# A change to a kernel

A Trainium2 kernel in raw Bass. Each change is traced through the code before it is run; then its result is given, and at the end why.

## The inputs

The reference program's inputs, by name, type and shape:

~~~text
L0_attn_hidden_states: float32 [4, 512, 256]
L0_attn_in_proj_w: float32 [1344, 256]
L0_attn_conv_w: float32 [768, 4]
L0_attn_conv_b: float32 [768]
L0_attn_dt_bias: float32 [64]
L0_attn_A_log: float32 [64]
L0_attn_D: float32 [64]
L0_attn_norm_w: float32 [512]
L0_attn_out_proj_w: float32 [256, 512]
L0_ffn_w_gate_up: float32 [2048, 256]
L0_ffn_w_proj: float32 [256, 1024]
~~~

## The kernel

This version passes the check below. Parts that the changes do not touch are left out, as marked.

~~~python
from contextlib import ExitStack
import numpy as np
import concourse.bass as bass
from concourse import mybir
F32 = mybir.dt.float32
F16 = mybir.dt.float16
BF16 = mybir.dt.bfloat16
ALU = mybir.AluOpType
ACT = mybir.ActivationFunctionType
P = 128
BATCH, SEQ, DM = 4, 512, 256
TPB = SEQ // P
TILES = BATCH * TPB
DIN, HEADS, STATE, TAPS = 512, 64, 128, 4
HD = DIN // HEADS
CONV = DIN + 2 * STATE
NCH = CONV // P
CB, CC = NCH - 2, NCH - 1
PROJ = DIN + CONV + HEADS
KT = DM // P
HID = 4 * DM
HALVES = HID // 512
HT = HID // P
GROUP = 64
EPS = 1e-5
EPS32 = float(np.finfo(np.float32).eps)
SIZES = [64, 32, 16, 8, 4, 2, 1]
LV = len(SIZES)
NSEG = LV + 1
SEG_END, SEG_START = LV - 1, LV
E_ALL, E_ONE = NSEG, NSEG + 1
XS2 = 2.0 ** 11
HS2 = 2.0 ** 10
# ... lines 34 to 36 left out
NQ = KT * 2 * HALVES + HT // 2
QR = 4
ITEMS = [[("level", l) for l in range(LV)] + [("off", 0)] * (i > 0) + [("state", 0)] * (i < TPB - 1)
         for i in range(TPB)]
FLAT = [(i, kind, l) for i in range(TPB) for kind, l in ITEMS[i]]
POOL_PRE = {1, 3, 5}
N_ITEMS = len(FLAT)
def is_pre(kind, l):
    return kind == "state" or (kind == "level" and l < LV - 1)
def on_pool(kind, l):
    return kind == "level" and l in POOL_PRE
FIRST_OF = [sum(len(x) for x in ITEMS[:i]) for i in range(TPB + 1)]
PRE_AT = [sum(is_pre(k, l) for _, k, l in FLAT[:n]) for n in range(N_ITEMS + 1)]
PREP_AT = [sum(is_pre(k, l) and on_pool(k, l) for _, k, l in FLAT[:n]) for n in range(N_ITEMS + 1)]
PREV_AT = [PRE_AT[n] - PREP_AT[n] for n in range(N_ITEMS + 1)]
POST_AT = [sum(k != "state" for _, k, _ in FLAT[:n]) for n in range(N_ITEMS + 1)]
ST_AT = [sum(k == "state" for _, k, _ in FLAT[:n]) for n in range(N_ITEMS + 1)]
ITEM_OF_PRE = [n for n in range(N_ITEMS) if is_pre(FLAT[n][1], FLAT[n][2])]
# ... lines 55 to 61 stand in the diff
    seg, blk = [], []
    for s in SIZES[:-1]:
        even = (r // s) % 2 == 0
        same = k // s == r // s
# ... lines 66 to 71 left out
def build(nc, x_in, wi_in, wo_in, wf_in, cw_in, cb_in, dtb_in, alog_in, d_in, nw_in, const_in, out):
    with ExitStack() as ctx:
        def sb(name, shape, dt=F32):
            return ctx.enter_context(nc.sbuf_tensor(name, shape, dt))
        def sem(name):
            return ctx.enter_context(nc.semaphore(name))
        bank = [ctx.enter_context(nc.psum_tensor(f"bank{i}", [P, 512], F32)) for i in range(8)]
        GB, UB = bank[0], bank[1]
        SCAN = [bank[2], bank[3]]
        TB = [bank[4], bank[5]]
        MB, OB = bank[6], bank[7]
        wi = sb("wi", [P, KT, PROJ])
        wo = sb("wo", [P, DIN // P, DM])
        wq = sb("wq", [P, NQ, 512], BF16)
        groups = sb("groups", [P, P], BF16)
# ... lines 87 to 94 left out
        ident = cst[:, 0:P]
# ... lines 96 to 99 left out
        xall = sb("xall", [P, TILES, DM])
# ... lines 101 to 105 left out
        xnT = sb("xnT", [P, KT, SEQ])
        xhi = sb("xhi", [P, KT, BATCH * SEQ], F16)
        xlo = sb("xlo", [P, KT, BATCH * SEQ], F16)
        sgate = sb("sgate", [P, 2 * TPB, DIN])
# ... lines 110 to 112 left out
        xcT = sb("xcT", [P, NCH, SEQ])
        xnat = sb("xnat", [P, TPB, DIN])
# ... lines 115 to 123 left out
        expo = sb("expo", [P, 2, NSEG + 2, HEADS])
# ... lines 125 to 128 left out
        src = sb("src", [P, XR, DIN])
        res = sb("res", [P, TR, DIN])
        yacc = sb("yacc", [P, 2, DIN])
        state = sb("state", [P, DIN])
        sdec = sb("sdec", [P, DIN])
        hg = sb("hg", [P, DIN])
        hgT = sb("hgT", [P, DIN])
        sqjunk = sb("sqjunk", [P, DIN])
        hgss = sb("hgss", [P, 1])
        hgv = sb("hgv", [P, 1])
        hgr = sb("hgr", [P, 2])
        tf = sb("tf", [P, 2, 512])
        fa = sb("fa", [P, 512])
        hh = sb("hh", [P, 2, HID])
        h, hn = hh[:, 0, :], hh[:, 1, :]
        hss = sb("hss", [P, 1])
        hv = sb("hv", [P, 1])
        hr = sb("hr", [P, 1])
# ... lines 147 to 155 stand in the diff
        sout = sb("sout", [P, 2, DM])
        mout = sb("mout", [P, DM])
        names = """x0_in xr_in wi_in wo_in wf_in small_in const_in
            groups_set mhalf_set aexp aneg_set convw_half wo_scaled
# ... lines 160 to 173 left out
        def heads(ap):
            return ap.rearrange("p (h q) -> p h q", q=HD)
        def spread(ap):
            return ap.unsqueeze(2).to_broadcast([P, HEADS, HD])
        def tile_of(t):
            return t if isinstance(t, int) else bass.ds(t, 1)
        def at_tile(buf, t):
            return buf[:, t, :] if isinstance(t, int) else buf[:, bass.ds(t, 1), :].rearrange("p o n -> p (o n)")
# ... lines 182 to 211 left out
        def _(pe):
            mm = nc.tensor.matmul
            def front_a(bb):
                pe.wait_ge(s["ln_xn"], bb * TPB + TPB)
                for k in range(KT):
                    for i in range(TPB):
                        last = nc.tensor.transpose(TB[k][:, P * i:P * (i + 1)], xn[:, i, P * k:P * (k + 1)], ident)
                    last.then_inc(s["xnT_ps"], 1)
                pe.wait_ge(s["xnT_sb"], bb * KT + KT)
                for i in range(TPB):
                    for k in range(KT):
                        last = mm(MB[:, HEADS * i:HEADS * (i + 1)], xnT[:, k, P * i:P * (i + 1)],
# ... lines 224 to 257 stand in the diff
                    last = mm(MB[:, HEADS * k:HEADS * (k + 1)], segm(k), at_tile(da_all, t), start=True, stop=True)
                last.then_inc(s["seg_ps"], 1)
                mm(OB[:, 0:P], xcT[:, CB, P * i:P * (i + 1)], xcT[:, CC, P * i:P * (i + 1)], start=True, stop=True)
                mm(OB[:, P:P + HEADS], ones, at_tile(da_all, t), start=True, stop=True).then_inc(s["g_ps"], 1)
                nc.tensor.transpose(TB[1][:, 0:P], xcT[:, CB, P * i:P * (i + 1)], ident).then_inc(s["bnat_ps"], 1)
# ... lines 263 to 273 left out
            def scan_item(b, n):
# ... lines 275 to 293 left out
                        pe.wait_ge(s["g_masked"], b * TPB + i + 1)
                    lhs = gmask[:, i % 2, l, :]
                elif kind == "off":
                    lhs = xcT[:, CC, P * i:P * (i + 1)]
# ... lines 298 to 308 stand in the diff
                        last = nc.tensor.transpose(TB[g][:, P * j:P * (j + 1)], hn[:, P * c:P * (c + 1)], ident)
                    last.then_inc(s["hT_ps"], 1)
                if i < TPB - 1:
                    pe.wait_ge(s["g_masked"], t + 2)
# ... lines 313 to 315 left out
                for g in range(2):
                    pe.wait_ge(s["hlo_sb"], 2 * t + g + 1)
                    for c in range(4 * g, 4 * g + 4):
                        for half in (hhiT, hloT):
                            last = mm(OB[:, 0:DM], half[:, P * c:P * (c + 1)],
                                      wq[:, KT * 2 * HALVES + c // 2, DM * (c % 2):DM * (c % 2 + 1)],
# ... lines 322 to 349 stand in the diff
                        pe.wait_ge(s["gate_silu"], (b + 1) * TPB + TPB)
                    elif i == 3 and more:
                        pe.wait_ge(s["conv_d"], (b + 1) * NCH + NCH - 2)
# ... lines 353 to 403 stand in the diff
            sequence(BATCH - 1, False)
        @block.scalar
        def _(act):
            def run(out_ap, in_ap, func, name, **kw):
                nc.scalar.activation(out_ap, in_ap, func, **kw).then_inc(s[name], 1)
            def front_a(bb):
                for k in range(KT):
                    act.wait_ge(s["xnT_ps"], bb * KT + k + 1)
                    run(xnT[:, k, :], TB[k][:], ACT.Copy, "xnT_sb")
# ... lines 413 to 424 stand in the diff
                    act.wait_ge(s["conv_out"], bb * NCH + c - 1)
                run(ca[:, c % 2, :], bank[c % 2][:], ACT.Identity, "conv_a",
                    scale=convw[:, c, 3:4], bias=convb[:, c:c + 1])
                run(cb[:, c % 2, 1:SEQ], bank[c % 2][:, 0:SEQ - 1], ACT.Copy, "conv_b", scale=convw[:, c, 2:3])
# ... lines 429 to 448 stand in the diff
                run(expo[:, i % 2, 0:NSEG, :], MB[:].rearrange("p (k h) -> p k h", h=HEADS), ACT.Exp, "exp_done")
                act.wait_ge(s["g_ps"], t + 1)
                run(expo[:, i % 2, E_ALL, :], OB[:, P:P + HEADS], ACT.Exp, "exp_done")
# ... lines 452 to 507 stand in the diff
        @block.gpsimd
        def _(pool):
            tt = nc.gpsimd.tensor_tensor
            def rsqrt(v, r, n_var, n_rstd, count):
                pool.wait_ge(s[n_var], count)
                tt(r, v, mhalf[:, 0:v.shape[1]], ALU.pow).then_inc(s[n_rstd], 1)
            def front_a(bb):
                rsqrt(vareps[:], rstd[:], "ln_vareps", "ln_rstd", bb + 1)
# ... lines 516 to 524 stand in the diff
                if l == min(POOL_PRE):
                    pool.wait_ge(s["xdt_sb"], b * TPB + i + 1)
                    pool.wait_ge(s["exp_done"], (b * TPB + i) * 3 + 1)
                if m >= XR:
# ... lines 529 to 540 stand in the diff
                       ALU.mult).then_inc(s["y_init"], 1)
                    pool.wait_ge(s["y_init"], t + 1)
                    pres = [n for n in range(lo, hi) if is_pre(*FLAT[n][1:]) and on_pool(*FLAT[n][1:])]
                    if pres:
                        pre(b, pres.pop(0))
                    for n in range(lo, hi):
                        kind = FLAT[n][1]
                        if pres and pres[0] <= n + 2:
                            pre(b, pres.pop(0))
                        if kind == "state":
                            if i > 0:
                                pool.wait_ge(s["exp_done"], t * 3 + 2)
# ... lines 553 to 586 stand in the diff
                    tt(wpos[:, j, :], wpos[:, j, :], wscale[:, j, :], ALU.mult).then_inc(s["q_hat"], 1)
            pool.wait_ge(s["xr_in"], 16)
            with pool.Fori(0, BATCH - 1) as b:
                sequence(b, True)
            sequence(BATCH - 1, False)
        @block.vector
        def _(dve):
            v = nc.vector
            stt = v.scalar_tensor_tensor
            def front_a(bb):
# ... lines 597 to 616 left out
            def front_dt(bb):
# ... lines 618 to 637 left out
                for k in (4, 3, 2, 1):
                    chain(stt(dacc[:], dacc[:], LOG1P[k], dw[:], ALU.add, ALU.mult))
                chain(stt(dacc[:], dacc[:], LOG1P[0], dz[:], ALU.add, ALU.mult))
# ... lines 641 to 651 stand in the diff
                    sh = TAPS - 1 - tap
                    stt(ca[:, c % 2, sh:SEQ], bank[c % 2][:, 0:SEQ - sh], convw[:, c, tap:tap + 1],
                        ca[:, c % 2, sh:SEQ], ALU.mult, ALU.add).then_inc(s[name], 1)
                    if j == 0:
                        dve.wait_ge(s["conv_c"], bb * NCH + c + 1)
# ... lines 657 to 673 stand in the diff
                v.tensor_tensor(heads(xdt[:, i % 2, :]), heads(xnat[:, i, :]), spread(at_tile(dt_all, t)),
                                ALU.mult).then_inc(s["xdt_sb"], 1)
                dve.wait_ge(s["exp_done"], t * 3 + 2)
                stt(gjunk, OB[:, 0:P], 1.0, ident, ALU.mult, ALU.mult,
                    accum_out=gdiag[:, i % 2:i % 2 + 1]).then_inc(s["g_diag"], 1)
# ... lines 679 to 683 left out
            def pre(b, n):
                i, kind, l = FLAT[n]
                m = PRE_AT[n]
                e = SEG_END if kind == "state" else l
                if m >= XR:
                    dve.wait_ge(s["item_ps"], b * N_ITEMS + ITEM_OF_PRE[m - XR] + 1)
                v.tensor_tensor(heads(src[:, m % XR, :]), heads(xdt[:, i % 2, :]), spread(expo[:, i % 2, e, :]),
                                ALU.mult).then_inc(s["pre_v"], 1)
            def half(b, i, q):
                t = b * TPB + i
                dve.wait_ge(s["ffn_tanh"], t * 2 + q + 1)
# ... lines 695 to 758 stand in the diff
            dve.wait_ge(s["groups_set"], 1)
# ... lines 760 to 766 stand in the diff
            v.tensor_scalar(convw[:], convw[:], 0.5, None, ALU.mult).then_inc(s["convw_half"], 1)
# ... lines 768 to 800 stand in the diff
def kernel(**inputs):
    import concourse.bacc as _bacc
    from concourse.bass_utils import run_bass_kernel_spmd as _run
# ... lines 804 to 830 left out
~~~

## The check

Each version is built for the chip and then run in the instruction-level simulator with its race detector on. The run must end, and the outputs must be finite and agree with the reference within bounds. A version can fail by a data race, a semaphore race, a deadlock, NaN or inf, wrong values, a read of memory that it has not written, or a refusal by the build. The simulator fills memory that was never written with NaN and refuses most reads of bytes that still belong to an earlier tile.

## Change 1, to the kernel above

~~~diff
--- before.py
+++ after.py
@@ -55,7 +55,10 @@
 N_PREP, N_PREV, N_POST, N_ST = PREP_AT[-1], PREV_AT[-1], POST_AT[-1], ST_AT[-1]
 XR, TR = 3, 3
 assert PRE_AT[-1] % XR == 0 and N_ITEMS % 2 == 0
+DOWN_AFTER = 1
 GU_AFTER = 3
+MAMBA_AFTER = 4
+SIDE_AFTER = 5
 def constants():
     k = np.arange(P)[:, None]
     r = np.arange(P)[None, :]
@@ -147,9 +150,9 @@
         hhiT = sb("hhiT", [P, HID], F16)
         hloT = sb("hloT", [P, HID], F16)
         wstage = hh[:].rearrange("p a (b c) -> p (a b) c", c=512)
-        q1 = yacc[:].rearrange("p a c -> p (a c)").bitcast(BF16).rearrange("p (a b c) -> p a b c", b=2, c=512)
-        q2 = tf[:].rearrange("p a c -> p (a c)").bitcast(BF16).rearrange("p (a b c) -> p a b c", b=2, c=512)
-        wabs, wscale, wpos, wneg = q1[:, 0], q1[:, 1], q2[:, 0], q2[:, 1]
+        wabs, wscale, wpos, wneg = (
+            buf[:].rearrange("p a c -> p (a c)")[:, 0:QR * 256].bitcast(BF16).rearrange("p (b c) -> p b c", c=512)
+            for buf in (yacc, tf, src, res))
         tgate, dden, gjunk = ct, dneg, fa[:, 0:P]
         tout = sb("tout", [P, DM])
         fout = sb("fout", [P, 2, DM])
@@ -224,34 +227,26 @@
                                   wi[:, k, DIN + CONV:PROJ], start=k == 0, stop=k == KT - 1)
                 last.then_inc(s["dt_ps"], 1)
                 pe.wait_ge(s["xlo_sb"], bb * KT + KT)
-            def front_gate(bb):
-                for i in range(TPB):
-                    if i >= 2:
-                        pe.wait_ge(s["gate_silu"], bb * TPB + i - 1)
-                    for k in range(KT):
-                        last = mm(bank[i % 2][:], xnT[:, k, P * i:P * (i + 1)], wi[:, k, 0:DIN],
-                                  start=k == 0, stop=k == KT - 1)
-                    last.then_inc(s["gate_ps"], 1)
+            def front_gate(bb, i):
+                if i >= 2:
+                    pe.wait_ge(s["gate_silu"], bb * TPB + i - 1)
+                for k in range(KT):
+                    last = mm(bank[i % 2][:], xnT[:, k, P * i:P * (i + 1)], wi[:, k, 0:DIN],
+                              start=k == 0, stop=k == KT - 1)
+                last.then_inc(s["gate_ps"], 1)
             def channels(bb, c):
+                if 2 <= c < CB:
+                    pe.wait_ge(s["conv_d"], bb * NCH + c - 1)
                 for k in range(KT):
                     last = mm(bank[c % 2][:], wi[:, k, DIN + P * c:DIN + P * (c + 1)], xnT[:, k, :],
                               start=k == 0, stop=k == KT - 1)
                 last.then_inc(s["conv_ps"], 1)
-            def front_x(bb):
+            def back_x(bb, i):
+                if i >= 2:
+                    pe.wait_ge(s["xnat_sb"], bb * TPB + i - 1)
                 for c in range(NCH - 2):
-                    if c >= 2:
-                        pe.wait_ge(s["conv_d"], bb * NCH + c - 1)
-                    channels(bb, c)
-            def back(b):
-                channels(b, CB)
-                channels(b, CC)
-                pe.wait_ge(s["conv_out"], b * NCH + NCH - 2)
-                for i in range(TPB):
-                    if i >= 2:
-                        pe.wait_ge(s["xnat_sb"], b * TPB + i - 1)
-                    for c in range(NCH - 2):
-                        last = nc.tensor.transpose(TB[i % 2][:, P * c:P * (c + 1)], xcT[:, c, P * i:P * (i + 1)], ident)
-                    last.then_inc(s["xnat_ps"], 1)
+                    last = nc.tensor.transpose(TB[i % 2][:, P * c:P * (c + 1)], xcT[:, c, P * i:P * (i + 1)], ident)
+                last.then_inc(s["xnat_ps"], 1)
             def prepare(b, i):
                 t = b * TPB + i
                 for k in range(NSEG):
@@ -298,11 +293,13 @@
                 else:
                     lhs = bnat[:, i, :]
                 mm(SCAN[n % 2][:], lhs, rhs, start=True, stop=True).then_inc(s["item_ps"], 1)
-            def ffn_down(b, i):
+            def ffn_down(b, i, more):
                 t = b * TPB + i
                 pe.wait_ge(s["h_norm"], t + 1)
                 if i < TPB - 1:
                     pe.wait_ge(s["bnat_sb"], t + 2)
+                elif more:
+                    pe.wait_ge(s["xnat_sb"], t + TPB + 1)
                 for g in range(2):
                     for j in range(4):
                         c = 4 * g + j
@@ -322,28 +319,40 @@
                                       start=n == 0, stop=n == 2 * HT - 1)
                             n += 1
                 last.then_inc(s["ffn_ps"], 1)
-            def mamba_down(b, i):
+            def mamba_down(b, i, more):
                 t = b * TPB + i
                 pe.wait_ge(s["hg_sb"], t + 1)
                 for c in range(DIN // P):
                     last = nc.tensor.transpose(TB[0][:, P * c:P * (c + 1)], hg[:, P * c:P * (c + 1)], ident)
                 last.then_inc(s["hgT_ps"], 1)
                 pe.wait_ge(s["hgT_sb"], t + 1)
-                if i < TPB - 1:
+                if i < TPB - 1 or more:
                     pe.wait_ge(s["exp_done"], (t + 1) * 3 + 1)
                 else:
                     pe.wait_ge(s["mamba_out"], t)
                 for c in range(DIN // P):
                     last = mm(MB[:, 0:DM], hgT[:, P * c:P * (c + 1)], wo[:, c, :], start=c == 0, stop=c == DIN // P - 1)
                 last.then_inc(s["mamba_ps"], 1)
+            def side(bb, i, j):
+                if i == 0 and j == 0:
+                    pe.wait_ge(s["bnat_sb"], (bb - 1) * TPB + 1)
+                    pe.wait_ge(s["exp_done"], (bb - 1) * TPB * 3 + 1)
+                    front_a(bb)
+                if i > 0 and j == 0:
+                    pe.wait_ge(s["ffn_h"], ((bb - 1) * TPB + i) * 2 + 2)
+                if i == 1:
+                    front_gate(bb, j)
+                if i == 2:
+                    channels(bb, j)
+                if i == 3 and j < 2:
+                    channels(bb, CB + j)
+                if i == 3 and j >= 2:
+                    back_x(bb, 2 * (j - 2))
+                    back_x(bb, 2 * (j - 2) + 1)
             def sequence(b, more):
-                back(b)
-                pe.wait_ge(s["dt_step"], (b + 1) * 12)
-                pe.wait_ge(s["conv_out"], b * NCH + NCH)
-                pe.wait_ge(s["xnat_sb"], b * TPB + TPB)
-                prepare(b, 0)
                 for i in range(TPB):
                     t = b * TPB + i
+                    lo, hi = FIRST_OF[i], FIRST_OF[i + 1]
                     if i == 0:
                         pe.wait_ge(s["conv_d"], b * NCH + NCH)
                     elif i == 2 and more:
@@ -353,51 +362,65 @@
                     else:
                         pe.wait_ge(s["ffn_h"], t * 2)
                     gate_up(b, i, 0)
-                    for n in range(FIRST_OF[i], FIRST_OF[i + 1]):
-                        if n == FIRST_OF[i] + GU_AFTER:
+                    for n in range(lo, hi):
+                        scan_item(b, n)
+                        if n == lo + DOWN_AFTER and i > 0:
+                            ffn_down(b, i - 1, more)
+                        if n == lo + GU_AFTER:
                             gate_up(b, i, 1)
-                        scan_item(b, n)
+                        if n == lo + MAMBA_AFTER and i > 0:
+                            mamba_down(b, i - 1, more)
+                        if more and n >= lo + SIDE_AFTER and n - lo - SIDE_AFTER < 3:
+                            side(b + 1, i, n - lo - SIDE_AFTER)
+                    if more:
+                        side(b + 1, i, 3)
                     if i < TPB - 1:
                         if i == 0:
+                            pe.wait_ge(s["bnat_sb"], t + 1)
                             pe.wait_ge(s["exp_done"], t * 3 + 2)
                             pe.wait_ge(s["g_masked"], t + 1)
+                            if more:
+                                pe.wait_ge(s["dt_raw"], b + 2)
                         else:
                             pe.wait_ge(s["mamba_out"], t)
                             pe.wait_ge(s["ffn_out"], t)
-                            if i == 1 and more:
-                                pe.wait_ge(s["dt_raw"], b + 2)
                         prepare(b, i + 1)
-                    ffn_down(b, i)
-                    mamba_down(b, i)
-                    if more and i == 0:
-                        pe.wait_ge(s["mamba_out"], t + 1)
-                        front_a(b + 1)
-                    if more and i == 1:
-                        pe.wait_ge(s["ffn_h"], t * 2 + 2)
-                        front_gate(b + 1)
-                    if more and i == 2:
-                        pe.wait_ge(s["ffn_h"], t * 2 + 2)
-                        front_x(b + 1)
+                ffn_down(b, TPB - 1, more)
                 if more:
-                    pe.wait_ge(s["ffn_h"], b * 2 * TPB + 2 * TPB)
                     pe.wait_ge(s["post"], b * N_POST + N_POST)
-                    pe.wait_ge(s["mamba_out"], b * TPB + TPB)
+                    pe.wait_ge(s["mamba_out"], b * TPB + TPB - 1)
                     pe.wait_ge(s["ffn_out"], b * TPB + TPB)
+                    pe.wait_ge(s["conv_out"], (b + 2) * NCH)
+                    pe.wait_ge(s["dt_step"], (b + 2) * 12)
+                    prepare(b + 1, 0)
+                mamba_down(b, TPB - 1, more)
             pe.wait_ge(s["const_in"], 16)
             pe.wait_ge(s["wi_in"], 16)
             front_a(0)
-            front_gate(0)
+            for i in range(TPB):
+                front_gate(0, i)
             pe.wait_ge(s["gate_silu"], TPB)
-            front_x(0)
-            pe.wait_ge(s["groups_set"], 4)
-            with pe.Fori(0, NQ // 2) as r:
-                for j in range(2):
-                    pe.wait_ge(s["q_abs"], r * 2 + j + 1)
-                    mm(SCAN[j][:], groups[:], wabs[:, j, :], start=True, stop=True).then_inc(s["q_sum"], 1)
-                pe.wait_ge(s["q_scale"], r * 2 + 2)
+            for c in range(NCH):
+                if c == CB:
+                    pe.wait_ge(s["conv_d"], NCH - 2)
+                channels(0, c)
+            pe.wait_ge(s["conv_out"], NCH - 2)
+            for i in range(TPB):
+                back_x(0, i)
+            pe.wait_ge(s["groups_set"], 3)
+            with pe.Fori(0, NQ // QR) as r:
+                for j in range(QR):
+                    pe.wait_ge(s["q_abs"], r * QR + j + 1)
+                    if j >= 2:
+                        pe.wait_ge(s["q_scale"], r * QR + j - 1)
+                    mm(SCAN[j % 2][:], groups[:], wabs[:, j, :], start=True, stop=True).then_inc(s["q_sum"], 1)
+                pe.wait_ge(s["q_scale"], r * QR + QR)
+            pe.wait_ge(s["dt_raw"], 1)
+            pe.wait_ge(s["xnat_sb"], TPB)
+            pe.wait_ge(s["conv_out"], NCH)
+            pe.wait_ge(s["dt_step"], 12)
+            prepare(0, 0)
             pe.wait_ge(s["q_done"], NQ)
-            pe.wait_ge(s["conv_d"], NCH - 2)
-            pe.wait_ge(s["dt_raw"], 1)
             pe.wait_ge(s["wo_scaled"], DIN // P)
             with pe.Fori(0, BATCH - 1) as b:
                 sequence(b, True)
@@ -413,12 +436,11 @@
                     run(tokens(xhi, k, bb * SEQ, SEQ), TB[k][:], ACT.Copy, "xhi_sb", scale=XS2)
                 act.wait_ge(s["dt_neg"], bb + 1)
                 run(dexp[:], dneg[:], ACT.Exp, "dt_exp")
-            def front_gate(bb):
-                for i in range(TPB):
-                    act.wait_ge(s["gate_ps"], bb * TPB + i + 1)
-                    if i >= 2:
-                        act.wait_ge(s["gate_silu"], bb * TPB + i - 1)
-                    run(tgate[:, i % 2, :], bank[i % 2][:], ACT.Tanh, "gate_tanh", scale=0.5)
+            def front_gate(bb, i):
+                act.wait_ge(s["gate_ps"], bb * TPB + i + 1)
+                if i >= 2:
+                    act.wait_ge(s["gate_silu"], bb * TPB + i - 1)
+                run(tgate[:, i % 2, :], bank[i % 2][:], ACT.Tanh, "gate_tanh", scale=0.5)
             def taps(bb, c):
                 act.wait_ge(s["conv_ps"], bb * NCH + c + 1)
                 if c >= 2:
@@ -429,20 +451,9 @@
             def conv_tanh(bb, c):
                 act.wait_ge(s["conv_e"], bb * NCH + c + 1)
                 run(ct[:, c % 2, :], ca[:, c % 2, :], ACT.Tanh, "conv_tanh")
-            def front_x(bb):
-                for c in range(NCH - 2):
-                    taps(bb, c)
-                    if c >= 1:
-                        conv_tanh(bb, c - 1)
-                conv_tanh(bb, NCH - 3)
-            def back(b):
-                taps(b, CB)
-                taps(b, CC)
-                conv_tanh(b, CB)
-                conv_tanh(b, CC)
-                for i in range(TPB):
-                    act.wait_ge(s["xnat_ps"], b * TPB + i + 1)
-                    run(xnat[:, i, :], TB[i % 2][:], ACT.Copy, "xnat_sb")
+            def back_x(bb, i):
+                act.wait_ge(s["xnat_ps"], bb * TPB + i + 1)
+                run(xnat[:, i, :], TB[i % 2][:], ACT.Copy, "xnat_sb")
             def prepare(b, i):
                 t = b * TPB + i
                 act.wait_ge(s["seg_ps"], t + 1)
@@ -452,56 +463,104 @@
                 run(expo[:, i % 2, E_ONE, :], at_tile(da_all, t), ACT.Exp, "exp_done")
                 act.wait_ge(s["bnat_ps"], t + 1)
                 run(bnat[:, i, :], TB[1][:, 0:P], ACT.Copy, "bnat_sb")
+            def half(b, i, q):
+                t = b * TPB + i
+                act.wait_ge(s["gu_ps"], t * 2 + q + 1)
+                run(tf[:, q, :], GB[:], ACT.Tanh, "ffn_tanh", scale=0.5 / XS2)
+            def norm_h(b, i):
+                t = b * TPB + i
+                act.wait_ge(s["ffn_h"], t * 2 + 2)
+                run(hn, h, ACT.Square, "h_sumsq", accum_out=hss[:])
+                act.wait_ge(s["h_sumsq"], t + 1)
+                k = 2.0 * XS2 * XS2 / HS2
+                run(hv[:], hss[:], ACT.Copy, "h_var", scale=k * k / HID / (2 * XS2 * XS2) ** 2,
+                    bias=EPS32 * k * k)
+            def scale_h(b, i):
+                t = b * TPB + i
+                act.wait_ge(s["h_rstd"], t + 1)
+                run(hn, h, ACT.Copy, "h_norm", scale=hr[:])
+            def split_h(b, i):
+                t = b * TPB + i
+                for g in range(2):
+                    act.wait_ge(s["hT_ps"], t * 2 + g + 1)
+                    run(hhiT[:, 512 * g:512 * (g + 1)], TB[g][:], ACT.Copy, "hhi_sb")
+            def norm_y(b, i):
+                t = b * TPB + i
+                act.wait_ge(s["hg_sb"], t + 1)
+                run(sqjunk[:], hg[:], ACT.Square, "hg_sumsq", accum_out=hgss[:])
+                act.wait_ge(s["hg_sumsq"], t + 1)
+                k = 4.0 * HS2
+                run(hgv[:], hgss[:], ACT.Copy, "hg_var", scale=k * k / DIN / 4.0, bias=EPS * k * k)
+            def out_tanh(b, i):
+                act.wait_ge(s["ffn_ps"], b * TPB + i + 1)
+                run(tout[:], OB[:, 0:DM], ACT.Tanh, "out_tanh", scale=0.5 / HS2)
+            def turn_y(b, i):
+                act.wait_ge(s["hgT_ps"], b * TPB + i + 1)
+                run(hgT[:], TB[0][:], ACT.Copy, "hgT_sb")
+            def side(bb, i, j):
+                if i == 0 and j == 0:
+                    front_a(bb)
+                if i == 1:
+                    front_gate(bb, j)
+                if i == 2:
+                    taps(bb, j)
+                    if j > 0:
+                        conv_tanh(bb, j - 1)
+                    if j == 3:
+                        conv_tanh(bb, j)
+                if i == 3 and j < 2:
+                    taps(bb, CB + j)
+                if i == 3 and j >= 2:
+                    conv_tanh(bb, CB + j - 2)
+                    if j == 2:
+                        act.wait_ge(s["y_init"], bb * TPB)
+                    back_x(bb, 2 * (j - 2))
+                    back_x(bb, 2 * (j - 2) + 1)
             def sequence(b, more):
-                back(b)
-                prepare(b, 0)
                 for i in range(TPB):
-                    t = b * TPB + i
-                    for q in range(2):
-                        act.wait_ge(s["gu_ps"], t * 2 + q + 1)
-                        run(tf[:, q, :], GB[:], ACT.Tanh, "ffn_tanh", scale=0.5 / XS2)
-                    act.wait_ge(s["ffn_h"], t * 2 + 2)
-                    run(hn, h, ACT.Square, "h_sumsq", accum_out=hss[:])
-                    act.wait_ge(s["h_sumsq"], t + 1)
-                    k = 2.0 * XS2 * XS2 / HS2
-                    run(hv[:], hss[:], ACT.Copy, "h_var", scale=k * k / HID / (2 * XS2 * XS2) ** 2,
-                        bias=EPS32 * k * k)
-                    act.wait_ge(s["h_rstd"], t + 1)
-                    run(hn, h, ACT.Copy, "h_norm", scale=hr[:])
+                    half(b, i, 0)
+                    if i > 0:
+                        split_h(b, i - 1)
+                        norm_y(b, i - 1)
+                    half(b, i, 1)
+                    if i > 0:
+                        out_tanh(b, i - 1)
+                        turn_y(b, i - 1)
+                    for j in range(4):
+                        if more:
+                            side(b + 1, i, j)
+                        if j == 1:
+                            norm_h(b, i)
+                        if j == 2:
+                            scale_h(b, i)
                     if i < TPB - 1:
                         prepare(b, i + 1)
-                    for g in range(2):
-                        act.wait_ge(s["hT_ps"], t * 2 + g + 1)
-                        run(hhiT[:, 512 * g:512 * (g + 1)], TB[g][:], ACT.Copy, "hhi_sb")
-                    act.wait_ge(s["hg_sb"], t + 1)
-                    run(sqjunk[:], hg[:], ACT.Square, "hg_sumsq", accum_out=hgss[:])
-                    act.wait_ge(s["hg_sumsq"], t + 1)
-                    k = 4.0 * HS2
-                    run(hgv[:], hgss[:], ACT.Copy, "hg_var", scale=k * k / DIN / 4.0, bias=EPS * k * k)
-                    act.wait_ge(s["hgT_ps"], t + 1)
-                    run(hgT[:], TB[0][:], ACT.Copy, "hgT_sb")
-                    act.wait_ge(s["ffn_ps"], t + 1)
-                    run(tout[:], OB[:, 0:DM], ACT.Tanh, "out_tanh", scale=0.5 / HS2)
-                    if more and i == 0:
-                        front_a(b + 1)
-                    if more and i == 1:
-                        front_gate(b + 1)
-                    if more and i == 2:
-                        front_x(b + 1)
+                split_h(b, TPB - 1)
+                out_tanh(b, TPB - 1)
+                if more:
+                    prepare(b + 1, 0)
+                norm_y(b, TPB - 1)
+                turn_y(b, TPB - 1)
             act.wait_ge(s["small_in"], 16 * 6)
             run(aneg[:], aneg[:], ACT.Exp, "aexp")
             front_a(0)
-            front_gate(0)
+            for i in range(TPB):
+                front_gate(0, i)
             act.wait_ge(s["convw_half"], 2)
-            front_x(0)
+            for c in range(NCH):
+                taps(0, c)
+                if c >= 1:
+                    conv_tanh(0, c - 1)
+            conv_tanh(0, NCH - 1)
+            for i in range(TPB):
+                back_x(0, i)
             with act.Fori(0, NQ // QR) as r:
                 act.wait_ge(s["wf_in"], r * 16 + 16)
                 for j in range(QR):
                     run(at_tile(wq, r * QR + j), wstage[:, j, :], ACT.Copy, "q_cast")
-                    if j >= 2:
-                        act.wait_ge(s["q_sum"], r * QR + j - 1)
-                    run(wabs[:, j % 2, :], wstage[:, j, :], ACT.Abs, "q_abs")
+                    run(wabs[:, j, :], wstage[:, j, :], ACT.Abs, "q_abs")
                 act.wait_ge(s["q_sum"], r * QR + QR)
+            prepare(0, 0)
             with act.Fori(0, BATCH - 1) as b:
                 sequence(b, True)
             sequence(BATCH - 1, False)
@@ -516,9 +575,6 @@
             def conv_add(bb, c):
                 pool.wait_ge(s["conv_d"], bb * NCH + c + 1)
                 tt(ca[:, c % 2, 1:SEQ], ca[:, c % 2, 1:SEQ], cb[:, c % 2, 1:SEQ], ALU.add).then_inc(s["conv_e"], 1)
-            def front_x(bb):
-                for c in range(NCH - 2):
-                    conv_add(bb, c)
             def pre(b, n):
                 i, kind, l = FLAT[n]
                 m = PRE_AT[n]
@@ -529,12 +585,33 @@
                     pool.wait_ge(s["item_ps"], b * N_ITEMS + ITEM_OF_PRE[m - XR] + 1)
                 tt(heads(src[:, m % XR, :]), heads(xdt[:, i % 2, :]), spread(expo[:, i % 2, l, :]),
                    ALU.mult).then_inc(s["pre_p"], 1)
+            def gate_y(b, i):
+                t = b * TPB + i
+                pool.wait_ge(s["y_add"], b * N_POST + POST_AT[FIRST_OF[i + 1]])
+                pool.wait_ge(s["gate_silu"], t + 1)
+                tt(hg[:], yacc[:, i % 2, :], at_tile(sgate, (b % 2) * TPB + i), ALU.mult).then_inc(s["hg_sb"], 1)
+            def norm_y(b, i):
+                rsqrt(hgv[:], hgr[:, i % 2:i % 2 + 1], "hg_var", "hg_rstd", b * TPB + i + 1)
+            def join(b, i):
+                t = b * TPB + i
+                pool.wait_ge(s["mamba_out"], t + 1)
+                pool.wait_ge(s["ffn_out"], t + 1)
+                tt(mout[:], sout[:, i % 2, :], fout[:, i % 2, :], ALU.mult).then_inc(s["out_prod"], 1)
+                pool.wait_ge(s["out_prod"], t + 1)
+                tt(at_tile(xall, t), at_tile(xall, t), mout[:], ALU.add).then_inc(s["out_ready"], 1)
+            def side(bb, i, j):
+                if i == 2:
+                    conv_add(bb, j)
+                if i == 3 and j < 2:
+                    conv_add(bb, CB + j)
             def sequence(b, more):
-                conv_add(b, CB)
-                conv_add(b, CC)
                 for i in range(TPB):
                     t = b * TPB + i
                     lo, hi = FIRST_OF[i], FIRST_OF[i + 1]
+                    if i > 0:
+                        gate_y(b, i - 1)
+                    if more and i == 0:
+                        front_a(b + 1)
                     pool.wait_ge(s["coef_sb"], t + 1)
                     pool.wait_ge(s["xnat_sb"], t + 1)
                     tt(heads(yacc[:, i % 2, :]), heads(xnat[:, i, :]), spread(coef[:, i % 2, :]),
@@ -553,34 +630,33 @@
                                 pool.wait_ge(s["state_new"], b * N_ST + i)
                                 tt(heads(sdec[:]), heads(state[:]), spread(expo[:, i % 2, E_ALL, :]),
                                    ALU.mult).then_inc(s["state_decay"], 1)
-                            continue
-                        r = POST_AT[n]
-                        pool.wait_ge(s["post"], b * N_POST + r + 1)
-                        if n > lo:
-                            pool.wait_ge(s["y_add"], b * N_POST + r)
-                        tt(yacc[:, i % 2, :], yacc[:, i % 2, :], res[:, r % TR, :], ALU.add).then_inc(s["y_add"], 1)
-                        if n == lo + GU_AFTER + 2:
-                            rsqrt(hv[:], hr[:], "h_var", "h_rstd", t + 1)
-                    pool.wait_ge(s["y_add"], b * N_POST + POST_AT[hi])
-                    pool.wait_ge(s["gate_silu"], t + 1)
-                    tt(hg[:], yacc[:, i % 2, :], at_tile(sgate, (b % 2) * TPB + i), ALU.mult).then_inc(s["hg_sb"], 1)
-                    rsqrt(hgv[:], hgr[:, i % 2:i % 2 + 1], "hg_var", "hg_rstd", t + 1)
-                    pool.wait_ge(s["mamba_out"], t + 1)
-                    pool.wait_ge(s["ffn_out"], t + 1)
-                    tt(mout[:], sout[:, i % 2, :], fout[:, i % 2, :], ALU.mult).then_inc(s["out_prod"], 1)
-                    pool.wait_ge(s["out_prod"], t + 1)
-                    tt(at_tile(xall, t), at_tile(xall, t), mout[:], ALU.add).then_inc(s["out_ready"], 1)
-                    if more and i == 0:
-                        front_a(b + 1)
-                    if more and i == 2:
-                        front_x(b + 1)
+                        else:
+                            r = POST_AT[n]
+                            pool.wait_ge(s["post"], b * N_POST + r + 1)
+                            if n > lo:
+                                pool.wait_ge(s["y_add"], b * N_POST + r)
+                            tt(yacc[:, i % 2, :], yacc[:, i % 2, :], res[:, r % TR, :], ALU.add)\
+                                .then_inc(s["y_add"], 1)
+                        if n == lo + 1 and i > 0:
+                            norm_y(b, i - 1)
+                        if n == lo + 6 and i > 0:
+                            join(b, i - 1)
+                        if more and n >= lo + SIDE_AFTER and n - lo - SIDE_AFTER < 3:
+                            side(b + 1, i, n - lo - SIDE_AFTER)
+                    if more:
+                        side(b + 1, i, 3)
+                    rsqrt(hv[:], hr[:], "h_var", "h_rstd", t + 1)
+                gate_y(b, TPB - 1)
+                norm_y(b, TPB - 1)
+                join(b, TPB - 1)
             nc.gpsimd.memset(mhalf[:], -0.5).then_inc(s["mhalf_set"], 1)
             pool.wait_ge(s["mhalf_set"], 1)
             front_a(0)
-            front_x(0)
-            with pool.Fori(0, NQ // 2) as r:
-                for j in range(2):
-                    c = r * 2 + j
+            for c in range(NCH):
+                conv_add(0, c)
+            with pool.Fori(0, NQ // QR) as r:
+                for j in range(QR):
+                    c = r * QR + j
                     pool.wait_ge(s["q_neg"], c + 1)
                     tt(wpos[:, j, :], wpos[:, j, :], wneg[:, j, :], ALU.subtract).then_inc(s["q_dir"], 1)
                     pool.wait_ge(s["q_dir"], c + 1)
@@ -641,11 +717,10 @@
                 chain(stt(at_tiles(dt_all, bb * TPB, TPB), dtraw[:], 0.0, dacc[:], ALU.max, ALU.add))
                 chain(v.tensor_tensor(at_tiles(da_all, bb * TPB, TPB), at_tiles(dt_all, bb * TPB, TPB),
                                       aneg[:].unsqueeze(1).to_broadcast([P, TPB, HEADS]), ALU.mult))
-            def front_gate(bb):
-                for i in range(TPB):
-                    dve.wait_ge(s["gate_tanh"], bb * TPB + i + 1)
-                    stt(at_tile(sgate, (bb % 2) * TPB + i), tgate[:, i % 2, :], 1.0, bank[i % 2][:],
-                        ALU.add, ALU.mult).then_inc(s["gate_silu"], 1)
+            def front_gate(bb, i):
+                dve.wait_ge(s["gate_tanh"], bb * TPB + i + 1)
+                stt(at_tile(sgate, (bb % 2) * TPB + i), tgate[:, i % 2, :], 1.0, bank[i % 2][:],
+                    ALU.add, ALU.mult).then_inc(s["gate_silu"], 1)
             def conv_taps(bb, c):
                 dve.wait_ge(s["conv_b"], bb * NCH + c + 1)
                 for j, (tap, name) in enumerate(((1, "conv_c"), (0, "conv_d"))):
@@ -657,17 +732,6 @@
             def conv_silu(bb, c):
                 dve.wait_ge(s["conv_tanh"], bb * NCH + c + 1)
                 stt(xcT[:, c, :], ct[:, c % 2, :], 1.0, ca[:, c % 2, :], ALU.add, ALU.mult).then_inc(s["conv_out"], 1)
-            def front_x(bb):
-                for c in range(NCH - 2):
-                    conv_taps(bb, c)
-                    if c >= 1:
-                        conv_silu(bb, c - 1)
-                conv_silu(bb, NCH - 3)
-            def back(b):
-                conv_taps(b, CB)
-                conv_taps(b, CC)
-                conv_silu(b, CB)
-                conv_silu(b, CC)
             def prepare(b, i):
                 t = b * TPB + i
                 dve.wait_ge(s["xnat_sb"], t + 1)
@@ -695,64 +759,88 @@
                 stt(fa[:], tf[:, q, :], 1.0, GB[:], ALU.add, ALU.mult).then_inc(s["ffn_a"], 1)
                 dve.wait_ge(s["ffn_a"], t * 2 + q + 1)
                 v.tensor_tensor(h[:, 512 * q:512 * (q + 1)], fa[:], UB[:], ALU.mult).then_inc(s["ffn_h"], 1)
-            def scan(b, i):
-                t = b * TPB + i
-                lo, hi = FIRST_OF[i], FIRST_OF[i + 1]
-                pres = [n for n in range(lo, hi) if is_pre(*FLAT[n][1:]) and not on_pool(*FLAT[n][1:])]
-                dve.wait_ge(s["xdt_sb"], t + 1)
-                dve.wait_ge(s["exp_done"], t * 3 + 3)
-                while pres and pres[0] <= lo + 1:
-                    pre(b, pres.pop(0))
-                half(b, i, 0)
-                for n in range(lo, hi):
-                    kind, l = FLAT[n][1:]
-                    if n == lo + GU_AFTER:
-                        half(b, i, 1)
-                    if pres and pres[0] <= n + 2:
-                        pre(b, pres.pop(0))
-                    dve.wait_ge(s["item_ps"], b * N_ITEMS + n + 1)
-                    if kind == "state":
-                        if i == 0:
-                            v.tensor_copy(state[:], SCAN[n % 2][:]).then_inc(s["state_new"], 1)
-                        else:
-                            dve.wait_ge(s["state_decay"], b * (N_ST - 1) + i)
-                            v.tensor_tensor(state[:], SCAN[n % 2][:], sdec[:], ALU.add).then_inc(s["state_new"], 1)
-                        continue
-                    e = SEG_START if kind == "off" else (E_ONE if l == LV - 1 else l)
-                    r = POST_AT[n]
-                    if r >= TR:
-                        dve.wait_ge(s["y_add"], b * N_POST + r - TR + 1)
-                    v.tensor_tensor(heads(res[:, r % TR, :]), heads(SCAN[n % 2][:]), spread(expo[:, i % 2, e, :]),
-                                    ALU.mult).then_inc(s["post"], 1)
-            def finish(b, i):
+            def split_h(b, i):
                 t = b * TPB + i
                 for g in range(2):
                     dve.wait_ge(s["hhi_sb"], t * 2 + g + 1)
                     v.tensor_tensor(hloT[:, 512 * g:512 * (g + 1)], TB[g][:], hhiT[:, 512 * g:512 * (g + 1)],
                                     ALU.subtract).then_inc(s["hlo_sb"], 1)
-                dve.wait_ge(s["mamba_ps"], t + 1)
-                dve.wait_ge(s["hg_rstd"], t + 1)
+            def ffn_out(b, i):
+                t = b * TPB + i
+                dve.wait_ge(s["out_tanh"], t + 1)
                 if i >= 2:
                     dve.wait_ge(s["out_prod"], t - 1)
+                stt(fout[:, i % 2, :], tout[:], 1.0, OB[:, 0:DM], ALU.add, ALU.mult).then_inc(s["ffn_out"], 1)
+            def mamba_out(b, i):
+                t = b * TPB + i
+                dve.wait_ge(s["hg_rstd"], t + 1)
+                dve.wait_ge(s["mamba_ps"], t + 1)
                 v.tensor_scalar(sout[:, i % 2, :], MB[:, 0:DM], hgr[:, i % 2:i % 2 + 1], None,
                                 ALU.mult).then_inc(s["mamba_out"], 1)
-                dve.wait_ge(s["out_tanh"], t + 1)
-                stt(fout[:, i % 2, :], tout[:], 1.0, OB[:, 0:DM], ALU.add, ALU.mult).then_inc(s["ffn_out"], 1)
+            def side(bb, i, j):
+                if i == 0 and j == 0:
+                    front_dt(bb)
+                if i == 1:
+                    front_gate(bb, j)
+                if i == 2:
+                    conv_taps(bb, j)
+                    if j > 0:
+                        conv_silu(bb, j - 1)
+                    if j == 3:
+                        conv_silu(bb, j)
+                if i == 3 and j < 2:
+                    conv_taps(bb, CB + j)
+                if i == 3 and j >= 2:
+                    conv_silu(bb, CB + j - 2)
             def sequence(b, more):
-                back(b)
-                prepare(b, 0)
                 for i in range(TPB):
-                    scan(b, i)
+                    t = b * TPB + i
+                    lo, hi = FIRST_OF[i], FIRST_OF[i + 1]
+                    pres = [n for n in range(lo, hi) if is_pre(*FLAT[n][1:]) and not on_pool(*FLAT[n][1:])]
+                    dve.wait_ge(s["xdt_sb"], t + 1)
+                    dve.wait_ge(s["exp_done"], t * 3 + 3)
+                    while pres and pres[0] <= lo + 1:
+                        pre(b, pres.pop(0))
+                    if more and i == 0:
+                        front_a(b + 1)
+                    if i > 0:
+                        dve.wait_ge(s["h_norm"], t)
+                    half(b, i, 0)
+                    for n in range(lo, hi):
+                        kind, l = FLAT[n][1:]
+                        if pres and pres[0] <= n + 2:
+                            pre(b, pres.pop(0))
+                        dve.wait_ge(s["item_ps"], b * N_ITEMS + n + 1)
+                        if kind == "state" and i == 0:
+                            v.tensor_copy(state[:], SCAN[n % 2][:]).then_inc(s["state_new"], 1)
+                        elif kind == "state":
+                            dve.wait_ge(s["state_decay"], b * (N_ST - 1) + i)
+                            v.tensor_tensor(state[:], SCAN[n % 2][:], sdec[:], ALU.add).then_inc(s["state_new"], 1)
+                        else:
+                            e = SEG_START if kind == "off" else (E_ONE if l == LV - 1 else l)
+                            r = POST_AT[n]
+                            if r >= TR:
+                                dve.wait_ge(s["y_add"], b * N_POST + r - TR + 1)
+                            v.tensor_tensor(heads(res[:, r % TR, :]), heads(SCAN[n % 2][:]),
+                                            spread(expo[:, i % 2, e, :]), ALU.mult).then_inc(s["post"], 1)
+                        if n == lo + DOWN_AFTER and i > 0:
+                            split_h(b, i - 1)
+                        if n == lo + GU_AFTER:
+                            half(b, i, 1)
+                        if n == lo + MAMBA_AFTER + 1 and i > 0:
+                            ffn_out(b, i - 1)
+                            mamba_out(b, i - 1)
+                        if more and n >= lo + SIDE_AFTER and n - lo - SIDE_AFTER < 3:
+                            side(b + 1, i, n - lo - SIDE_AFTER)
+                    if more:
+                        side(b + 1, i, 3)
                     if i < TPB - 1:
                         prepare(b, i + 1)
-                    finish(b, i)
-                    if more and i == 0:
-                        front_a(b + 1)
-                        front_dt(b + 1)
-                    if more and i == 1:
-                        front_gate(b + 1)
-                    if more and i == 2:
-                        front_x(b + 1)
+                split_h(b, TPB - 1)
+                ffn_out(b, TPB - 1)
+                if more:
+                    prepare(b + 1, 0)
+                mamba_out(b, TPB - 1)
             dve.wait_ge(s["x0_in"], 16)
             front_a(0)
             v.memset(groups[:], 0.0).then_inc(s["groups_set"], 1)
@@ -760,7 +848,6 @@
             for g in range(P // GROUP):
                 at = slice(GROUP * g, GROUP * (g + 1))
                 v.memset(groups[at, at], 1.0).then_inc(s["groups_set"], 1)
-            v.memset(mout[:, 0:1], 0.0).then_inc(s["groups_set"], 1)
             dve.wait_ge(s["small_in"], 16 * 6)
             dve.wait_ge(s["aexp"], 1)
             v.tensor_scalar(aneg[:], aneg[:], -1.0, None, ALU.mult).then_inc(s["aneg_set"], 1)
@@ -768,33 +855,41 @@
             v.tensor_scalar(convb[:], convb[:], 0.5, None, ALU.mult).then_inc(s["convw_half"], 1)
             dve.wait_ge(s["convw_half"], 2)
             front_dt(0)
-            front_gate(0)
-            front_x(0)
+            for i in range(TPB):
+                front_gate(0, i)
+            for c in range(NCH):
+                conv_taps(0, c)
+                if c >= 1:
+                    conv_silu(0, c - 1)
+            conv_silu(0, NCH - 1)
             above = 0.5 * (1.0 + 2.0 ** -8)
             def quant_rest(c, j):
                 dve.wait_ge(s["q_hat"], c + 1)
                 v.tensor_tensor(wpos[:, j, :], wpos[:, j, :], at_tile(wq, c), ALU.subtract).then_inc(s["q_diff"], 1)
                 dve.wait_ge(s["q_diff"], c + 1)
                 v.tensor_tensor(at_tile(wq, c), at_tile(wq, c), wpos[:, j, :], ALU.add).then_inc(s["q_done"], 1)
-            with dve.Fori(0, NQ // 2) as r:
-                for j in range(2):
-                    c = r * 2 + j
-                    dve.wait_ge(s["q_sum"], c + 1)
-                    dve.wait_ge(s["q_cast"], c + 1)
-                    v.tensor_scalar(wscale[:, j, :], SCAN[j][:], 1.0 / GROUP, 1e-8, ALU.mult, ALU.max)\
-                        .then_inc(s["q_scale"], 1)
-                    dve.wait_ge(s["q_scale"], c + 1)
-                    stt(wpos[:, j, :], wscale[:, j, :], above, at_tile(wq, c), ALU.mult, ALU.is_lt)\
-                        .then_inc(s["q_pos"], 1)
-                    stt(wneg[:, j, :], wscale[:, j, :], -above, at_tile(wq, c), ALU.mult, ALU.is_gt)\
-                        .then_inc(s["q_neg"], 1)
-                for j in range(2):
-                    quant_rest(r * 2 + j, j)
-                dve.wait_ge(s["q_done"], r * 2 + 2)
+            def quant_signs(c, j):
+                dve.wait_ge(s["q_sum"], c + 1)
+                v.tensor_scalar(wscale[:, j, :], SCAN[j % 2][:], 1.0 / GROUP, 1e-8, ALU.mult, ALU.max)\
+                    .then_inc(s["q_scale"], 1)
+                dve.wait_ge(s["q_scale"], c + 1)
+                stt(wpos[:, j, :], wscale[:, j, :], above, at_tile(wq, c), ALU.mult, ALU.is_lt)\
+                    .then_inc(s["q_pos"], 1)
+                stt(wneg[:, j, :], wscale[:, j, :], -above, at_tile(wq, c), ALU.mult, ALU.is_gt)\
+                    .then_inc(s["q_neg"], 1)
+            with dve.Fori(0, NQ // QR) as r:
+                for j in range(QR):
+                    quant_signs(r * QR + j, j)
+                    if j >= 2:
+                        quant_rest(r * QR + j - 2, j - 2)
+                for j in range(QR - 2, QR):
+                    quant_rest(r * QR + j, j)
+                dve.wait_ge(s["q_done"], r * QR + QR)
             dve.wait_ge(s["wo_in"], 16)
             for c in range(DIN // P):
                 v.tensor_scalar(wo[:, c, :], wo[:, c, :], normw[:, c:c + 1], None, ALU.mult).then_inc(s["wo_scaled"], 1)
             dve.wait_ge(s["xr_in"], 16)
+            prepare(0, 0)
             with dve.Fori(0, BATCH - 1) as b:
                 sequence(b, True)
             sequence(BATCH - 1, False)
~~~

### Trace

1. Hunks in order.
- Constants: DOWN_AFTER 1, MAMBA_AFTER 4, SIDE_AFTER 5.
- Quantiser views wabs, wscale, wpos, wneg now lie in yacc, tf, src, res, four slots each.
- PE: front_gate, channels and back_x become per-step; ffn_down and mamba_down take `more`; new `side`; sequence reordered; startup now does all six channels and prepare(0, 0). Touches banks 0 to 7, TB, MB, OB.
- Scalar: per-step functions, plus a four-step loop of side, norm_h, scale_h; semaphores h_var, h_rstd, conv_a, conv_b, conv_tanh.
- Pool: gate_y, norm_y, join, side; rsqrt of hv moves to the end of each tile.
- Vector: split_h, ffn_out, mamba_out, side; quantiser loop of QR = 4; the mout memset and the q_cast wait leave.

2. Quantiser views. yacc and tf hold 2*512 = 1024 fp32 per partition, and src and res 3*512. `[:, 0:QR * 256]` is 1024 fp32, or 2048 bf16, so [4, 512]. It fits. NQ = 2*2*2 + 4 = 12, giving three trips of four.

3. Quantiser ordering. At r=0, j=2, PE waits q_scale >= 1 before reusing bank 2; Vector raises it after reading slot 0's sum. j=3 waits 2. At r=1, wabs slot 0 is rewritten after ACT's q_sum >= 4; wscale, wpos and wneg are rewritten after Vector's q_done >= 4. Is wq read before its cast, now that q_cast is not awaited? ACT issues q_cast before q_abs, ScalarE is strict FIFO, and q_sum follows q_abs. The same engine's earlier instruction is thus ahead of the increment. groups_set reaches 1 + 2 = 3 with the mout memset gone, and PE waits for 3.

4. Startup channels. NCH = 6, CB = 4. c=2 waits conv_d 1, c=3 waits 2, c=4 waits 4, and c=5 reuses bank 1, already covered by 4. ACT runs taps(c) then conv_tanh(c-1), Vector conv_taps(c) then conv_silu(c-1), Pool conv_add(c). No cycle. back_x follows conv_out >= 4. prepare(0, 0) has dt_raw 1, xnat_sb 4, conv_out 6 and dt_step 12 before it.

5. Item counts: tiles have 8, 9, 9, 8 items; FIRST_OF = 0, 8, 17, 26, 34. Side steps j = 0, 1, 2 follow items lo+5, lo+6, lo+7, and j = 3 follows the item loop. All four run in every tile.

6. Tile 0, b=0. PE's side waits bnat_sb 1 and exp_done 1, then front_a(1) uses TB and MB. Does it overwrite MB before mamba_out of the previous batch is read, at b=1? The PE's own later items need Vector posts issued behind mamba_out(0, 3), so the read is earlier. Vector now runs front_a(b + 1) before half(b, 0, 0); its body is left out, including whether it waits for anything of ACT's front_a. That stays open.

7. Tile 1, b=0. PE waits ffn_h (0+1)*2+2 = 4, then gates 0 and 1; j=2 waits gate_silu 4+1 = 5, which Vector raises at its own j=0. ACT reaches j=2, runs side(1, 1, 2), then scale_h(0, 1). Pool's side for i=1 does nothing, so Pool reaches rsqrt and raises h_rstd to 2. ACT goes on to j=3. That tile closes.

8. Tile 2, b=0, bb=1, t=2. Does the same placement hold when Pool's side has work? ACT's loop:
- j=0: taps(1, 0).
- j=1: taps(1, 1), conv_tanh(1, 0), then norm_h(0, 2).
- j=2: taps(1, 2), conv_tanh(1, 1), then scale_h(0, 2), which does `act.wait_ge(s["h_rstd"], t + 1)`, so 3.
- j=3: taps(1, 3), behind that wait.

9. Who raises h_rstd to 3? Only Pool's `rsqrt(hv[:], hr[:], "h_var", "h_rstd", t + 1)`, now placed after `if more: side(b + 1, i, 3)`. For i=2 that side call is conv_add(1, 3), whose first line is `pool.wait_ge(s["conv_d"], bb * NCH + c + 1)`, so conv_d >= 6+3+1 = 10.

10. Who raises conv_d to 10? Startup gives 6, and conv_taps(1, 0..2) give 9. The tenth is Vector's conv_taps(1, 3), which begins `dve.wait_ge(s["conv_b"], bb * NCH + c + 1)`, so conv_b >= 10. conv_b is raised only in ACT's taps: 6 at startup, then 7, 8, 9 at j = 0, 1, 2. The tenth is in taps(1, 3) at j=3, which stands after scale_h(0, 2) in ACT's program.

11. The cycle: ACT in scale_h waits for Pool's third h_rstd; Pool in conv_add(1, 3) waits for the tenth conv_d; Vector in conv_taps(1, 3) waits for the tenth conv_b; ACT has not issued that activation. Could a surplus count break it? Each semaphore is at exactly 2, 9 and 9. The earlier h_rstd increments come from tiles 0 and 1 alone, one per tile. Instructions of one queue are not issued past a wait, so taps(1, 3) cannot come forward. In the old Pool code the rsqrt came at item lo + 5, before front_x, so no such cycle existed.

12. Remaining places. At i=3, Pool's j=2 and j=3 steps are empty, and ACT does taps(CB) and taps(CC) at j=0 and 1, before scale_h, so that tile has no such cycle. back_x(1, 0) at tile 3 has no conv_out wait; the `ffn_h` wait at j=0 follows Vector's conv_silu(1, 3) in queue order. xnat's rewrite is held by `act.wait_ge(s["y_init"], bb * TPB)`. Vector's conv_silu of CB at j=2 follows item_ps 34, so the "off" item has read xcT[CC]. ffn_down(3, more) waits xnat_sb (b+2)*4 before reusing TB.

13. Weighing. No unordered access turned up before tile 2 in the printed lines; the hidden front_a stays open. The cycle of step 11 does not depend on timing and is met in the first trip of the batch loop. The forecast is a run that stops with ACT, Pool and Vector waiting on one another.

Verdict before the run: it deadlocks (chance of passing: 3 in 100).

### Result

The version deadlocked.

~~~text
DeadlockException: Deadlock detected!
simulate(): machine quiescent with 12 timeline(s) still parked — deadlock:
  Core 0: ACT waits for PL, PL waits for DVE, DVE waits for ACT.
  The program has branches, so an instruction said to be still to come may never run.
  Core 0: ACT is stuck at I-1666 (Activation, kernel.py:431): h_rstd (Sem173) is 2 and must be >= 3. PL I-2004 (TensorTensor, kernel.py:572) adds 1 on each pass of its loop, and PL is stuck in that loop at I-2218; 7 more instructions would add to it.
  Core 0: PL is stuck at I-2218 (TensorTensor, kernel.py:577): conv_d (Sem144) is 9 and must be >= 10. DVE I-3245 (TensorScalarPtr, kernel.py:728) adds 1 on each pass of its loop, and DVE is stuck in that loop at I-3282; 5 more instructions would add to it.
  Core 0: DVE is stuck at I-3282 (TensorScalarPtr, kerne
~~~

## Trying a fix

Steps 8 to 11 found it: ACT holds at h_rstd 2 of 3, PL at conv_d 9 of 10, and DVE, whose entry is cut, at `conv_b`. Pool must raise `h_rstd` before conv_add(1, 3); moving only that `rsqrt` keeps ACT's placement.

~~~diff
--- before.py
+++ after.py
@@ -644,7 +644,7 @@
                         if more and n >= lo + SIDE_AFTER and n - lo - SIDE_AFTER < 3:
                             side(b + 1, i, n - lo - SIDE_AFTER)
+                    rsqrt(hv[:], hr[:], "h_var", "h_rstd", t + 1)
                     if more:
                         side(b + 1, i, 3)
-                    rsqrt(hv[:], hr[:], "h_var", "h_rstd", t + 1)
                 gate_y(b, TPB - 1)
                 norm_y(b, TPB - 1)
~~~

`h_var` 3 comes from ACT at j = 1, which needs only conv_add(1, 0), already issued by Pool. ACT's taps(1, 2) precede scale_h, so conv_add(1, 2) also finishes before the moved `rsqrt`. Then taps(1, 3) can follow. No count or buffer changes, and `h_var` still orders the rewrite of `hr` after its last read. The main risk is a race or wait in a later tile or batch that the deadlock hid; the printed waits there appear to close. Chance of passing: 84 in 100.

The patched version passed the check.

The pass confirms that moving one `rsqrt` cures the fault; the version was not run on a chip. All side steps stay, and conv_add(1, 3) now queues behind that `rsqrt`. "needs only conv_add(1, 0)" is too narrow: `norm_h` also waits for `ffn_h` 6 from Vector. "Pool must raise" is too strong: ACT could instead call `scale_h` after its j = 3 side step, an order no run tested.

## Why change 1 failed

The deciding rule comes from the code: each queue stops at its own wait, so a producer must not stand behind a call that needs work its consumer issues only after waiting for it. Before the change both ends were safe: Pool's `rsqrt` stood in the item loop, and ACT issued `h_norm` ahead of all of `front_x(b + 1)`. A chip would hang too, since no increment outside the circle exists; the hang page of the Trainium skill names unsatisfiable semaphore waits as a cause.

The trace in hindsight. The forecast was right, and steps 8 to 11 decided it. Step 6 leaned on left-out lines: it takes the PE scan items to wait for Vector posts, and the lines of `scan_item` that would hold those waits are not printed. It also left Vector's early `front_a(b + 1)` open; the failing run settles that doubt for the first trip, since its counts show that tiles 0 and 1 got through. The tile 3 orders in step 12 were never reached by the failing run; the patched version did reach them.

To carry over. When per-tile work is split into steps interleaved on several in-order queues, compare for each tile where every engine places a producer against the interleaved call beside it, and check that no call placed before it needs something its consumer's engine issues only after the wait.
